# A change to a kernel

A Trainium2 kernel in raw Bass. Each change is traced through the code before it is run; then its result is given, and at the end why.

## The inputs

From the reference program:

~~~python
kernel_name = 'mk_gnn_preln_d2_gnn_r32_a3cde5'
~~~

The reference program's inputs, by name, type and shape:

~~~text
x: float32 [3125, 128]
src: int32 [100000]
dst: int32 [100000]
edge_weight: float32 [100000]
L0_gnn_ln1_g: float32 [128]
L0_gnn_ln1_b: float32 [128]
L0_gnn_W_head: float32 [128, 128]
L0_gnn_W_tail: float32 [128, 128]
L0_gnn_W_ent: float32 [128, 128]
L0_gnn_attn: float32 [1, 8, 16]
L0_gnn_ln2_g: float32 [128]
L0_gnn_ln2_b: float32 [128]
L0_gnn_W_ff1: float32 [512, 128]
L0_gnn_b_ff1: float32 [512]
L0_gnn_W_ff2: float32 [128, 512]
L0_gnn_b_ff2: float32 [128]
L1_gnn_W0: float32 [128, 128]
L1_gnn_b0: float32 [128]
L1_gnn_W1: float32 [128, 128]
L1_gnn_b1: float32 [128]
L1_gnn_W2: float32 [128, 128]
L1_gnn_b2: float32 [128]
~~~

## The kernel

This version passes the check below. Parts that the changes do not touch are left out, as marked.

~~~python
from contextlib import ExitStack
import concourse.bass as bass
from concourse import mybir
F32 = mybir.dt.float32
BF16 = mybir.dt.bfloat16
I32 = mybir.dt.int32
ALU = mybir.AluOpType
ACT = mybir.ActivationFunctionType
AX = mybir.AxisListType
P = 128
N_NODES = 3125
N_EDGES = 100000
F = 128
BN = 125
NB = N_NODES // BN
HEADS, HD = 8, 16
D_FF = 4 * F
FFC = D_FF // P
HOPS, ALPHA, SLOPE, EPS = 5, 0.15, 0.2, 1e-5
LAYERS = 3
TILES = -(-N_EDGES // P)
CHUNKS = 16
ITEM_COUNT = N_EDGES // P + NB
G = 4
SLOTS = 4
PER_ITER = G * SLOTS
ITEMS = -(-ITEM_COUNT // PER_ITER) * PER_ITER
ITERS = ITEMS // PER_ITER
GROUPS = ITERS * SLOTS
CI = ITEMS // CHUNKS
L = CI * P
GB = -(-GROUPS // P)
KB = -(-ITEMS // P)
BANK = 512
BPB = BANK // F
BANKS = -(-NB // BPB)
BIG = 1e30
PAD_ITEMS = ITEMS - ITEM_COUNT
FULL_ITERS = ITERS - PAD_ITEMS
assert PAD_ITEMS < CI and CI == ITERS
AHEAD = SLOTS - 1
TABLES = HOPS - 1
WN = 5
WINDOWS = N_NODES // WN
WPB = BN // WN
WIN_ITEM_COUNT = N_EDGES // P + WINDOWS
BG = 4
BSLOTS = SLOTS // 2
BUILD_HOPS = HOPS - 1
KW = -(-WIN_ITEM_COUNT // P)
WIN_ITEMS = KW * P
BUILD_ITERS = WIN_ITEMS // (BUILD_HOPS * BSLOTS * BG)
CELL = NB * WN
assert CELL == BN
ROW = P
WIN_SPARE = BSLOTS * BG
RING = 5
assert 1 < FULL_ITERS < BUILD_ITERS < ITERS and SLOTS == 2 * BSLOTS and BG * NB * WN <= BANK
assert WINDOWS * WN == N_NODES and WPB * WN == BN and BUILD_ITERS * BUILD_HOPS * BSLOTS * BG == WIN_ITEMS
NEXT_BANK = (5, 6, 5, 6, 7)
assert NB % RING == 0 and len(NEXT_BANK) == RING
KEY = 32
assert KEY > NB
ROUND = 1.5 * 2.0 ** 23
PROJ = [(q // 2 * BANKS + q % 2 * BPB, min(NB, q // 2 * BANKS + (BPB if q % 2 == 0 else BANKS))) for q in range(7)]
assert PROJ[0][0] == 0 and PROJ[-1][1] == NB and all(p[1] == q[0] for p, q in zip(PROJ, PROJ[1:])) and 2 * BPB - 1 == BANKS
SCANS = 4
EXP_PARTS = 3
RADIX_BITS = 6
RADIX = 1 << RADIX_BITS
SORT_PASSES = 2
assert N_NODES + BN < RADIX ** SORT_PASSES
W_SUMS = (NB + 1) * F
MASKS = 9
assert PER_ITER == CHUNKS and ITEMS % CHUNKS == 0 and CHUNKS * HEADS == P and NB * BN == N_NODES
assert W_SUMS + NB + 1 <= BANKS * BANK and BANKS < 8
def bank_buckets(k):
    return k * BPB, min(NB, (k + 1) * BPB)
PARTS = ((0, (BANKS + 1) // 2), ((BANKS + 1) // 2, BANKS))
def part_buckets(part):
    return part[0] * BPB, min(NB, part[1] * BPB)
def gnn_stack(nc, a, out):
    ctx = ExitStack()
    with ctx:
        def sb(name, shape, dt=F32):
            return ctx.enter_context(nc.sbuf_tensor(name, shape, dt))
        def sem(name):
            return ctx.enter_context(nc.semaphore(name))
        def dram(name, shape, dt=F32):
            return nc.dram_tensor(name, shape, dt, kind="Internal").ap()
        tab_he = dram("tab_he", (N_NODES, 2 * F))
        edge_fe = dram("edge_fe", (P, ITEMS, F))
        tab_f = dram("tab_f", (N_NODES, F))
        FIELDS = ("src", "dst", "edge_weight")
# ... lines 95 to 103 left out
        ps = ctx.enter_context(nc.psum_tensor("ps", [P, 8 * BANK], F32))
        def bank(k, n=BANK):
            return ps[:, k * BANK:k * BANK + n]
# ... lines 107 to 112 left out
        ex_it = sb("ex_it", [P, ITEMS, HEADS])
        bucket_row = sb("bucket_row", [1, KB * P], I32)
        stage = sb("stage", [P, SLOTS, G], I32)
# ... lines 116 to 157 left out
        U = sb("U", [P, 3 * L])
# ... lines 159 to 161 left out
        KEY_MAIN = L - P
# ... lines 163 to 165 left out
        def part(n):
            at[0] += n
            assert at[0] <= 3 * L
            return U[:, at[0] - n:at[0]]
# ... lines 170 to 177 left out
        ga = ga_flat.rearrange("p (s n) -> p s n", s=SLOTS)[:, :, 0:G * F].rearrange("p s (g f) -> p s g f", g=G)
        ffa = ga_flat[:, 0:FFC * BPB * BN].rearrange("p (c n) -> p c n", c=FFC)
        hot_flat = part(SLOTS * G * BN)
        hot = hot_flat.rearrange("p (s g f) -> p s g f", s=SLOTS, g=G)
# ... lines 182 to 195 left out
        def sort_part(*shape):
            n = shape[0] if len(shape) == 1 else shape[0] * shape[1]
            sort_at[0] += n
            assert sort_at[0] <= 2 * NB * F
            v = U[:, sort_at[0] - n:sort_at[0]]
            return v if len(shape) == 1 else v.rearrange("p (t c) -> p t c", c=shape[1])
# ... lines 202 to 217 left out
        win_tmp = [U[:, 3 * WIN_ITEMS + k * WINDOWS:3 * WIN_ITEMS + (k + 1) * WINDOWS] for k in range(3)]
        assert 4 * WIN_ITEMS <= 2 * NB * F and 3 * WIN_ITEMS + 3 * WINDOWS <= 2 * NB * F and 3 * F + 2 * D_FF <= WIN_ITEMS
        cols_at = 2 * NB * F
        assert 4 * WIN_ITEMS <= (NB + 1) * F + NB * BN
# ... lines 222 to 227 left out
        def gap_part(s_, j, n):
            gap_at[0] += s_ * j * n
            return gap_f[:, gap_at[0] - s_ * j * n:gap_at[0]].rearrange("p (s j n) -> p s j n", s=s_, j=j)
        hot_p = gap_part(2, BG, P)
        prod = gap_part(2, BG, CELL)
        win_acc = gap_part(BSLOTS, BG, ROW)
        spare0 = gap_part(1, 1, WIN_SPARE)[0:1, 0, 0, :]
        dinv_row = gap_f[:, 0:N_NODES]
        wide = WPB * ROW
        ex_flat = ex_it[:].rearrange("p i h -> p (i h)")
        ring = [ex_flat[:, 0:wide], ex_flat[:, wide:2 * wide], fe_a[:].rearrange("p b f -> p (b f)")[:, 0:wide],
                x_sb.rearrange("p b f -> p (b f)")[:, 0:wide], ga_flat[:, 0:wide]]
        def cells_of(u):
            return ring[u][0:BN].rearrange("p (w n) -> p w n", n=ROW)[:, :, 0:CELL].rearrange(
                "p w (b d) -> p w b d", b=NB)
        turned_q = hot_flat[:, 0:RING * BN].rearrange("p (u n) -> p u n", n=BN)
# ... lines 244 to 257 left out
        acc_ready = sem("acc_ready")
        acc_out = [sem(f"acc_out{u}") for u in range(BSLOTS)]
        hops_done = sem("hops_done")
        sum_link = sem("sum_link")
# ... lines 262 to 286 left out
        key_out = sem("key_out")
        key_in = sem("key_in")
        key_free = sem("key_free")
        weights_turned = sem("weights_turned")
        weights_ready = sem("weights_ready")
        staged = sem("staged")
        hots_ready = sem("hots_ready")
        hots_used = sem("hots_used")
        item_degs = sem("item_degs")
        item_degs_out = sem("item_degs_out")
        degs_ready = sem("degs_ready")
        hot_turned = sem("hot_turned")
        hot_t_out = sem("hot_t_out")
        tails_ready = sem("tails_ready")
        scaled = sem("scaled")
        stored = [sem(f"stored{k}") for k in range(SLOTS)]
        loaded = [sem(f"loaded{k}") for k in range(SLOTS)]
        edges_copied = sem("edges_copied")
        edges_sorted = sem("edges_sorted")
        order_known = sem("order_known")
        sort_masks = sem("sort_masks")
        sort_in = sem("sort_in")
        sort_counted = sem("sort_counted")
        sort_summed = sem("sort_summed")
        sort_hot = sem("sort_hot")
        sort_prefix = sem("sort_prefix")
        sort_link = sem("sort_link")
        sort_ranked = sem("sort_ranked")
        sort_begun = sem("sort_begun")
        sort_moved = sem("sort_moved")
        sort_split = sem("sort_split")
        begun = sem("begun")
        got = [sem(f"got{k}") for k in range(SLOTS)]
        zeros_set = sem("zeros_set")
        slide_set = sem("slide_set")
        scores_done = sem("scores_done")
        tails_out = sem("tails_out")
        sums_out = sem("sums_out")
        gcn_done = sem("gcn_done")
        msgs_ready = sem("msgs_ready")
        groups_done = sem("groups_done")
        step_link = sem("step_link")
        var_ready = sem("var_ready")
        std_ready = sem("std_ready")
        logs_ready = sem("logs_ready")
        h_ready = sem("h_ready")
        turned = sem("turned")
        turned_out = sem("turned_out")
        proj_done = sem("proj_done")
        proj_out = sem("proj_out")
        table_ready = sem("table_ready")
        table_out = sem("table_out")
        score_turned = sem("score_turned")
        score_out = sem("score_out")
        ends_ready = sem("ends_ready")
        ends_turned = sem("ends_turned")
        carry_ready = sem("carry_ready")
        carry_turned = sem("carry_turned")
        shifted = sem("shifted")
        exps_ready = sem("exps_ready")
        sums_known = sem("sums_known")
        sum_logs_ready = sem("sum_logs_ready")
        shares_ready = sem("shares_ready")
        exp_turned = sem("exp_turned")
        exp_out = sem("exp_out")
        ff1_done = sem("ff1_done")
        ff1_out = sem("ff1_out")
        ff2_done = sem("ff2_done")
        ff2_out = sem("ff2_out")
        x_again = sem("x_again")
        x_used = sem("x_used")
        y_out = sem("y_out")
        def staged_before(s):
            return GROUPS + AHEAD + (s - 1) * GROUPS
        def got_at(s, r, k, r0):
            if k < SLOTS - 1:
                return r * (16 * G) + 16 * G * (ITERS * s + 1)
            skipped = PAD_ITEMS * s
            if r0 < FULL_ITERS:
                return r * (16 * G) + 16 * (G * (ITERS * s + 1) - skipped)
            return r * (16 * (G - 1)) + 16 * (G * ITERS * s - skipped + FULL_ITERS + G - 1)
        def cut(*at):
            return list(zip(at[:-1], at[1:]))
        def msgs_before(s):
            return GROUPS + 1 + 2 * s * GROUPS
        def item_of(r, k, ahead=0):
            return r * PER_ITER + (k + ahead) * G
        def win_item(s, r, u, j=0):
            return r * (BSLOTS * BG) + ((s - 1) * BUILD_ITERS * BSLOTS * BG + u * BG + j)
        def steps_before(s):
            return (s - 1) * BUILD_ITERS * BSLOTS
        WIN_COUNT_AT, WIN_GATHER_AT, WIN_ROWS_AT, WIN_TURN_AT, WIN_OUT_AT = 8, 14, 22, 26, 31
        KEY_LOAD_AT, KEY_AT, KEY_AT2 = 33, 38, 40
        KEY_PER_ITER = CHUNKS // 4
        WHY_BOUNDED = "a count of the NB bounds at or below the item"
        WHY_WINDOWS = "a window or a spare row after them"
        def buckets_of(pe, i):
            _, b = nc.values_load_multi_w_load_instructions(bucket_row[0:1, bass.ds(i, G)], engines=(pe.engine,),
                                                            min_val=0, max_val=NB,
                                                            skip_runtime_bounds_check_because=WHY_BOUNDED)
            return b
        def proj_view(q, col):
            k, n = q % 2 * BPB, PROJ[q][1] - PROJ[q][0]
            return ps[0:BN, k * BANK:(k + n) * BANK].rearrange("p (k n) -> p k n", n=BANK)[:, :, col * F:(col + 1) * F]
        def turned_rows(v):
            return ps[:, (4, 6, 0)[v] * BANK:(4, 6, 0)[v] * BANK + KB * P]
        def nodes_of(table):
            return table.rearrange("(b p) f -> p b f", p=BN)
        LOADS = 3 + 3 + LAYERS + 6 + LAYERS
        block = ctx.enter_context(nc.Block())
        @block.sync
        def _(sp):
            in_rows = {n: a[n][0:TILES * P].rearrange("(p t) -> p t", p=P) for n in FIELDS}
            sp.dma_start(dst_all, in_rows["dst"]).then_inc(dst_in, 16)
            sp.dma_start(dst_next, a["dst"][1:TILES * P + 1].rearrange("(p t) -> p t", p=P)).then_inc(dst_in, 16)
            for k, n in enumerate(FIELDS):
                of = a[n] if n != "edge_weight" else a[n].bitcast(I32)
                sp.dma_start(srt[:, k, :], of[0:TILES * P].rearrange("(t e) -> t e", e=P)).then_inc(edges_copied, 16)
            sp.dma_start(h0[0:BN], nodes_of(a["x"])).then_inc(x_in, 16)
# ... lines 406 to 419 left out
            sp.wait_ge(edges_copied, 16 * 3)
            with sp.If(sp.value_load(disorder[0:1, 0:1], min_val=0, max_val=TILES * P) != 0):
                sp.dma_start(s_raw.bitcast(I32), in_rows["src"]).then_inc(sort_in, 16)
                sp.dma_start(s_digit, in_rows["edge_weight"]).then_inc(sort_in, 16)
# ... lines 424 to 446 left out
            sp.wait_ge(table_ready, 1)
            sp.dma_start(nodes_of(tab_he[:, 0:F]), na[0:BN]).then_inc(table_out, 16)
            sp.dma_start(nodes_of(tab_he[:, F:2 * F]), x_sb[0:BN]).then_inc(table_out, 16)
            for r0, r1 in cut(0, WIN_OUT_AT, *range(KEY_LOAD_AT, KEY_LOAD_AT + 5), FULL_ITERS, ITERS):
                if r0 == WIN_OUT_AT:
                    sp.wait_ge(win_known, 1)
# ... lines 453 to 461 left out
                if KEY_LOAD_AT <= r0 < KEY_LOAD_AT + 4:
                    for c in range((r0 - KEY_LOAD_AT) * KEY_PER_ITER, (r0 - KEY_LOAD_AT + 1) * KEY_PER_ITER):
                        own = item_key_d[c].rearrange("r e -> (r e)")
                        sp.dma_start(key[c * HEADS:(c + 1) * HEADS, :],
                                     own[0:KEY_MAIN].partition_broadcast(HEADS)).then_inc(key_in, 16)
                        sp.dma_start(key_last[c * HEADS:(c + 1) * HEADS, :],
                                     own[KEY_MAIN:L].partition_broadcast(HEADS)).then_inc(key_in, 16)
                with sp.Fori(r0, r1) as r:
                    for k in range(SLOTS):
                        sp.wait_ge(got[k], got_at(0, r, k, r0))
                        sp.dma_start(edge_fe[:, bass.ds(item_of(r, k), G), :],
                                     ga_wide[:, k, :, F:2 * F]).then_inc(stored[k], 16)
            sp.wait_ge(shares_ready, EXP_PARTS)
            for k in range(SLOTS):
                sp.wait_ge(stored[k], 16 * (ITERS + (k == SLOTS - 1)))
            with sp.Fori(0, ITERS) as r:
                for k in range(SLOTS):
                    sp.wait_ge(groups_done, r * SLOTS + (k + 1))
                    sp.dma_start(ga[:, k], edge_fe[:, bass.ds(item_of(r, k), G), :]).then_inc(loaded[k], 16)
            for u in range(BSLOTS):
                sp.sem_inc(acc_out[u], 16 * BG)
            sp.wait_ge(targets_ready, 1)
            for n in range(HOPS):
                if n:
                    with sp.Fori(0, BUILD_ITERS) as r:
                        for u in range(BSLOTS):
                            _, to = nc.values_load_multi_w_load_instructions(
                                target[0:1, bass.ds(win_item(n, r, u), BG)], engines=(sp.engine,), min_val=0,
                                max_val=WINDOWS + WIN_SPARE - 1, skip_runtime_bounds_check_because=WHY_WINDOWS)
                            sp.wait_ge(acc_ready, r * BSLOTS + (steps_before(n) + u + 2))
                            for j in range(BG):
                                sp.dma_start(adj[:, bass.ds(to[j], 1), :].rearrange("p w c -> p (w c)"),
                                             win_acc[:, u, j, :]).then_inc(acc_out[u], 16)
                if n < HOPS - 1:
                    for k in range(BANKS):
                        b0, b1 = bank_buckets(k)
                        sp.wait_ge(sums_out, n * BANKS + k + 1)
                        sp.dma_start(nodes_of(tab_f)[:, b0:b1], na[0:BN, b0:b1]).then_inc(table_out, 16)
            for u in range(BSLOTS):
                sp.wait_ge(acc_out[u], 16 * BG * (BUILD_HOPS * BUILD_ITERS + 1))
            sp.wait_ge(dinv_ready, 1)
            sp.dma_start(dinv_d.rearrange("(b p) -> p b", p=BN), dinv[0:BN],
                         allow_slow_non_contiguous=True).then_inc(dinv_out, 16)
            buckets_d = adj[:, 0:WINDOWS, :].rearrange("p (q w) c -> p q (w c)", q=NB)
            def load_bucket(u, q):
                sp.dma_start(ring[u], buckets_d[:, bass.ds(q, 1), :].rearrange("p q c -> p (q c)")
                             ).then_inc(adj_in[u], 16)
            sp.wait_ge(hops_done, 1)
# ... lines 510 to 517 left out
            for n in range(LAYERS):
                last = n == LAYERS - 1
                if not last:
                    passes = [(0, NB // RING - 1, RING), (NB // RING - 1, NB // RING, RING - NB)]
                else:
                    passes = [(0, NB // RING - 1, RING)]
                for r0, r1, ahead in passes:
                    with sp.Fori(r0, r1) as r:
                        for u in range(RING):
                            sp.wait_ge(conv_done, r * RING + (n * NB + u + 1))
                            load_bucket(u, r * RING + (u + ahead))
            for k in range(BANKS):
                b0, b1 = bank_buckets(k)
# ... lines 531 to 535 left out
        def _(pool):
# ... lines 537 to 548 left out
                      allow_small_or_imprecise_dtypes=True).then_inc(masks_set, 1)
            pool.iota(grp_i[:, 0, :].rearrange("p (k g) -> p k g", g=G), pattern=[[G * P, GB], [1, G]],
                      base=G * (P - 1), channel_multiplier=-G).then_inc(masks_set, 1)
            pool.memset(slide[:], 0.0).then_inc(masks_set, 1)
            pool.wait_ge(masks_set, MASKS)
            pool.memset(slide[:, P - 1:P], 1.0).then_inc(slide_set, 1)
            pool.wait_ge(order_known, 1)
            with pool.If(pool.value_load(disorder[0:1, 0:1], min_val=0, max_val=TILES * P) != 0):
                pool.iota(s_iota, pattern=[[1, RADIX]], base=0, channel_multiplier=0,
                          allow_small_or_imprecise_dtypes=True).then_inc(sort_masks, 1)
                pool.memset(s_lower, 1.0).then_inc(sort_masks, 1)
                pool.wait_ge(sort_masks, 2)
                pool.affine_select(out=s_lower, in_=s_lower, compare_op=ALU.is_gt, fill=0.0, base=0,
                                   pattern=[[1, P]], channel_multiplier=-1).then_inc(sort_masks, 1)
                for n in range(SORT_PASSES):
                    with pool.Fori(0, TILES) as r:
                        pool.wait_ge(sort_ranked, r + (n * TILES + 1))
                        pool.sem_inc(sort_begun, 1)
                        pool.indirect_dma_start(packed[n], bass.IndirectOffsetOnAxis(
                            ap=s_rank[:, 3:4].bitcast(I32), axis=0), s_move, None).then_inc(sort_moved, 16)
                pool.wait_ge(sort_moved, 16 * TILES * SORT_PASSES)
            pool.wait_ge(edges_sorted, 1)
            pool.wait_ge(tiles_known, 1)
            tiles = srt.rearrange("t n e -> t (n e)")
            for k in range(KB):
                pool.indirect_dma_start(row_all[:, k, :], None, tiles,
                                        bass.IndirectOffsetOnAxis(ap=item_t[:, k:k + 1], axis=0)).then_inc(rows_in, 16)
            def gather_pass(before, table, to, r0=0, r1=ITERS):
                with pool.Fori(r0, r1) as r:
                    for k in range(SLOTS):
                        pool.wait_ge(staged, r * SLOTS + (before + k + 1))
                        pool.sem_inc(begun, 1)
                        for j in range(G - (k == SLOTS - 1 and r0 >= FULL_ITERS)):
                            pool.indirect_dma_start(
                                to[:, k, j, :], None, table,
                                bass.IndirectOffsetOnAxis(ap=stage[:, k, j:j + 1], axis=0)).then_inc(got[k], 16)
            pool.wait_ge(table_out, 2 * 16)
            gather_pass(0, tab_he, ga_wide, 0, WIN_GATHER_AT)
            pool.wait_ge(win_known, 1)
            for k in range(KW):
                pool.indirect_dma_start(win_all[:, k, :].bitcast(I32), None, tiles,
                                        bass.IndirectOffsetOnAxis(ap=win_t[:, k:k + 1], axis=0)).then_inc(win_rows_in, 16)
            for r0, r1 in cut(WIN_GATHER_AT, FULL_ITERS, ITERS):
                gather_pass(0, tab_he, ga_wide, r0, r1)
            links = [0]
            def chain(ins):
                links[0] += 1
                ins.then_inc(pool_link, 1)
                pool.wait_ge(pool_link, links[0])
            g = nc.gpsimd
            pool.wait_ge(wrow_in, 16)
            pool.wait_ge(exp_out, -(-CI // BPB))
            chain(g.memset(win_acc, 0.0))
            chain(g.memset(win_same[:, 0:1], 0.0))
            chain(g.tensor_tensor(win_same[:, 1:], wrow[:, :-1], wrow[:, 1:], ALU.subtract))
            chain(g.tensor_tensor(win_same[:, 1:], win_same[:, 1:],
                                  ones[:, 0:1].to_broadcast([P, WIN_ITEMS - 1]), ALU.add))
            chain(g.iota(spare0, pattern=[[1, WIN_SPARE]], base=WINDOWS, channel_multiplier=0,
                         allow_small_or_imprecise_dtypes=True))
            spares = spare0.unsqueeze(1).to_broadcast([1, WIN_ITEMS // WIN_SPARE, WIN_SPARE])
            of_steps = [x_.rearrange("o (i s) -> o i s", s=WIN_SPARE) for x_ in (wrow[0:1], wtmp, target[:])]
            chain(g.tensor_tensor(of_steps[1], of_steps[0], spares, ALU.subtract))
            chain(g.tensor_tensor(wrow[0:1, :-1], win_same[0:1, 1:], wtmp[:, :-1], ALU.mult))
            chain(g.tensor_copy(wrow[0:1, WIN_ITEMS - 1:], wtmp[:, WIN_ITEMS - 1:]))
            chain(g.tensor_tensor(wtmp, wtmp, wrow[0:1], ALU.subtract))
            chain(g.tensor_tensor(of_steps[1], of_steps[1], spares, ALU.add))
            g.tensor_copy(target[:], wtmp).then_inc(targets_ready, 1)
            for s in range(1, HOPS):
                pool.wait_ge(table_out, 16 * (2 + s * BANKS))
                for r0, r1 in cut(0, FULL_ITERS, ITERS):
                    gather_pass(staged_before(s), tab_f, ga, r0, r1)
        @block.scalar
        def _(act):
            def std(n, part=(0, BANKS)):
                c0, c1 = part_buckets(part)
                act.wait_ge(var_ready, n)
                nc.scalar.activation(stat[0:BN, 2, c0:c1], stat[0:BN, 1, c0:c1], ACT.Sqrt).then_inc(std_ready, 1)
            def turn_out(n, part):
                for k in range(*part):
                    b0, b1 = bank_buckets(k)
                    act.wait_ge(turned, n * BANKS + k + 1)
                    nc.scalar.copy(hT[:, b0 * BN:b1 * BN], bank(k, (b1 - b0) * BN)).then_inc(turned_out, 1)
            def stage_group(r, k, ahead=0):
                to = (k + ahead) % SLOTS
                nc.scalar.copy(stage[:, to, :], src_it[:, bass.ds(item_of(r, k, ahead), G)]).then_inc(staged, 1)
            def stage_pass(s):
                with act.Fori(0, ITERS) as r:
                    for k in range(SLOTS):
                        act.wait_ge(groups_done, r * SLOTS + (s * GROUPS + k + 1))
                        stage_group(r, k)
            std(1)
# ... lines 640 to 657 left out
            nc.scalar.activation(log_deg[0:BN], log_deg[0:BN], ACT.Ln).then_inc(logs_ready, 1)
            def score_groups(r0, r1):
                with act.Fori(r0, r1) as r:
                    for k in range(SLOTS):
                        act.wait_ge(hot_turned, r * SLOTS + (k + 1))
                        nc.scalar.copy(hot_t[:, k % 2], bank(k % 2)[0:BN].rearrange("p (g e) -> p g e", g=G)
                                       ).then_inc(hot_t_out, 1)
                        act.wait_ge(scores_done, r * SLOTS + (SLOTS + k))
                        act.wait_ge(stored[(k + AHEAD) % SLOTS], r * 16 + 16)
                        stage_group(r, k, AHEAD)
            score_groups(0, WIN_TURN_AT)
            for n in range(4):
                act.wait_ge(win_turned, n + 1)
                nc.scalar.copy(win_to[n], ps[:, 4 * BANK:4 * BANK + WIN_ITEMS].rearrange("p (k e) -> p k e", e=P)
                               ).then_inc(win_cols, 1)
            score_groups(WIN_TURN_AT, ITERS)
            act.wait_ge(key_free, 1)
            act.wait_ge(win_out, 64)
# ... lines 676 to 728 left out
        def _(pe):
            def clear(banks):
                for k in banks:
                    nc.tensor.matmul(bank(k), zeros[:, 0:P], zeros[:], start=True, stop=False, skip_group_check=True)
            def sum_pass(s):
                for r0, r1 in ((0, BUILD_ITERS), (BUILD_ITERS, ITERS)) if s else ((0, ITERS),):
                    sum_groups(s, r0, r1, s > 0 and r0 == 0)
            def sum_groups(s, r0, r1, building):
                with pe.Fori(r0, r1) as r:
                    for k in range(SLOTS):
                        if building and k % 2 == 0:
                            u = k // 2
                            pe.wait_ge(prod_ready, r * BSLOTS + (steps_before(s) + u + 1))
                            pe.wait_ge(acc_ready, r * BSLOTS + (steps_before(s) + u + 1))
                            for j in range(BG):
                                mm = nc.tensor.matmul(ps[:, 7 * BANK + j * CELL:7 * BANK + (j + 1) * CELL],
                                                      hot_p[:, u, j, :], prod[:, u, j, :], start=True, stop=True)
                            mm.then_inc(cell_sums, 1)
                        buckets = buckets_of(pe, item_of(r, k))
                        pe.wait_ge(msgs_ready, r * (2 * SLOTS) + (msgs_before(s) + 2 * (k + 1)))
                        for j, b in enumerate(buckets):
                            if s == 1:
# ... lines 751 to 753 left out
                            mm = nc.tensor.matmul(ps[0:BN, bass.ds(b * F, F)], hot[:, k, j, :], ga[:, k, j, :],
                                                  start=False, stop=False, skip_group_check=True)
                        mm.then_inc(groups_done, 1)
            def turn(n, rows_, part):
                pe.wait_ge(h_ready, len(PARTS) * n + PARTS.index(part) + 1)
                for k in range(*part):
                    b0, b1 = bank_buckets(k)
                    for b in range(b0, b1):
                        t = nc.tensor.transpose(bank(k)[:, (b - b0) * BN:(b - b0 + 1) * BN], rows_[0:BN, b, :],
                                                ident[0:BN, 0:BN])
                    t.then_inc(turned, 1)
# ... lines 765 to 829 left out
            pe.wait_ge(bucket_in, 16)
            def score_groups(r0, r1):
                with pe.Fori(r0, r1) as r:
                    for k in range(SLOTS):
                        pe.wait_ge(msgs_ready, r * SLOTS + (k + 1))
                        for j in range(G):
                            t = nc.tensor.transpose(bank(k % 2)[0:BN, j * P:(j + 1) * P], hot[:, k, j, :], ident[:])
# ... lines 837 to 860 left out
            score_groups(WIN_TURN_AT, ITERS)
            pe.wait_ge(scores_done, SLOTS + GROUPS)
            by_chunk = ex_it[:].rearrange("p (j c) h -> p j (c h)", c=CHUNKS)
            for n in range(-(-CI // BPB)):
# ... lines 865 to 926 left out
            def next_product(n, r, u):
                pe.wait_ge(conv_out, r * RING + (n * NB + u + 1))
                if n or u >= 2:
                    pe.wait_ge(next_out, r * RING + (n * NB + u - 1))
                nc.tensor.matmul(bank(NEXT_BANK[u], F)[0:BN], turned_q[:, u, :],
                                 w_gcn[:, n + 1, :] if n < LAYERS - 1 else ident[:],
                                 start=True, stop=True).then_inc(next_done, 1)
            for n in range(LAYERS):
                rows_ = (nb_, na)[n % 2]
                if n:
                    pe.wait_ge(next_out, n * NB)
                with pe.Fori(0, NB // RING) as r:
                    for u in range(RING):
                        pe.wait_ge(loops_in, r * RING + (n * NB + u + 1))
                        cells = cells_of(u)
                        for b in range(NB):
                            mm = nc.tensor.matmul(bank(u, BN).rearrange("p (w d) -> p w d", d=WN), rows_[0:BN, b, :],
                                                  cells[:, :, b, :], start=(b == 0), stop=(b == NB - 1))
                        mm.then_inc(conv_done, 1)
                        if u:
                            next_product(n, r, u - 1)
                    next_product(n, r, RING - 1)
        @block.vector
        def _(dve):
            count = [0]
            def link(ins):
                count[0] += 1
                ins.then_inc(dve_link, 1)
                dve.wait_ge(dve_link, count[0])
            v = nc.vector
            def tt(to, x, y, op):
                link(v.tensor_tensor(to, x, y, op))
            def layernorm(to, x, scratch, n, part=(0, BANKS)):
                c0, c1 = part_buckets(part)
                to, x, scratch = (y[0:BN, c0:c1] for y in (to, x, scratch))
                mean, var, dev, inv = (stat[0:BN, k, c0:c1] for k in range(4))
                link(v.tensor_reduce(mean, x, AX.X, ALU.add))
                link(v.tensor_scalar(mean, mean, 1.0 / F, None, ALU.mult))
                tt(to, x, over_f(mean), ALU.subtract)
                tt(scratch, to, to, ALU.mult)
                link(v.tensor_reduce(inv, scratch, AX.X, ALU.add))
                v.tensor_scalar(var, inv, 1.0 / F, EPS, ALU.mult, ALU.add).then_inc(var_ready, 1)
                dve.wait_ge(std_ready, n)
                link(v.reciprocal(inv, dev))
                tt(to, to, over_f(inv), ALU.mult)
            def over_f(x):
                return x.unsqueeze(2).to_broadcast([BN, x.shape[1], F])
            def over_nodes(k, n=NB):
                return rowvec[0:BN, k:k + 1, :].to_broadcast([BN, n, F])
            def onehots(to, r, k, ahead=0):
                return v.tensor_tensor(to[:, (k + ahead) % SLOTS],
                                       dloc[:, bass.ds(item_of(r, k, ahead), G)].unsqueeze(2).to_broadcast([P, G, BN]),
                                       iota_bn.unsqueeze(1).to_broadcast([P, G, BN]), ALU.is_equal)
            def message_pass(s):
                for r0, r1 in cut(0, 1, FULL_ITERS, BUILD_ITERS, ITERS) if s else cut(0, ITERS):
                    if s and r0 == BUILD_ITERS:
                        build_sums(s, BUILD_ITERS - 1, BSLOTS - 1)
                    message_groups(s, r0, r1, s > 0 and r0 < BUILD_ITERS)
                dve.wait_ge(groups_done, SLOTS + (s + 1) * GROUPS)
            def build_factors(s, r, u):
                i = win_item(s, r, u)
                v.tensor_tensor(hot_p[:, u], win_p[:, bass.ds(i, BG)].unsqueeze(2).to_broadcast([P, BG, P]),
                                iota_p[:].unsqueeze(1).to_broadcast([P, BG, P]), ALU.is_equal)
                for j in range(BG):
                    i = win_item(s, r, u, j)
                    ins = v.tensor_scalar(prod[:, u, j, :], iota_bn, win_b[:, bass.ds(i, 1)], win_w[:, bass.ds(i, 1)],
                                          ALU.is_equal, ALU.mult)
                ins.then_inc(prod_ready, 1)
            def build_sums(s, r, u):
                dve.wait_ge(cell_sums, r * BSLOTS + (steps_before(s) + u + 1))
                dve.wait_ge(acc_out[u], r * (16 * BG) + 16 * BG * ((s - 1) * BUILD_ITERS + 1))
                for j in range(BG):
                    before = win_acc[:, u, j - 1, 0:CELL] if j else win_acc[:, (u - 1) % BSLOTS, BG - 1, 0:CELL]
                    ins = v.scalar_tensor_tensor(
                        out=win_acc[:, u, j, 0:CELL], in0=before,
                        scalar=win_same[:, bass.ds(win_item(s, r, u, j), 1)],
                        in1=ps[:, 7 * BANK + j * CELL:7 * BANK + (j + 1) * CELL], op0=ALU.mult, op1=ALU.add)
                    if j < BG - 1:
                        ins.then_inc(sum_link, 1)
                        dve.wait_ge(sum_link, r * (BSLOTS * (BG - 1)) + ((steps_before(s) + u) * (BG - 1) + j + 1))
                ins.then_inc(acc_ready, 1)
                dve.wait_ge(acc_ready, r * BSLOTS + (steps_before(s) + u + 2))
            def message_groups(s, r0, r1, building):
                with dve.Fori(r0, r1) as r:
                    for k in range(SLOTS):
                        if building and k % 2 == 0:
                            build_factors(s, r, k // 2)
                            if k or r0:
                                build_sums(s, r if k else r - 1, (k // 2 - 1) % BSLOTS)
                        if s == 0:
                            dve.wait_ge(loaded[k], r * 16 + 16)
                        else:
                            dve.wait_ge(got[k], got_at(s, r, k, r0))
                        onehots(hot, r, k).then_inc(msgs_ready, 1)
                        i = item_of(r, k)
                        rows_ = ga[:, k].rearrange("p g (h d) -> p (g h) d", h=HEADS)
                        by = ex_it[:, bass.ds(i, G), :].rearrange("p g h -> p (g h)").unsqueeze(2).to_broadcast(
                            [P, G * HEADS, HD])
                        v.tensor_tensor(rows_, rows_, by, ALU.mult).then_inc(msgs_ready, 1)
            def sort_edges():
                sort_count = [0]
                def chain(ins):
                    sort_count[0] += 1
                    ins.then_inc(sort_link, 1)
                    dve.wait_ge(sort_link, sort_count[0])
                dve.wait_ge(sort_in, 32)
                chain(v.memset(edges, 0.0))
                chain(v.tensor_copy(edges[:, :, 0], s_raw.bitcast(I32)))
                chain(v.tensor_copy(edges[:, :, 1], dst_allf))
                chain(v.tensor_copy(edges[:, :, 2], s_digit))
                dve.wait_ge(sort_masks, 3)
                for n in range(SORT_PASSES):
                    if n:
                        dve.wait_ge(sort_in, 32 + 16 * n)
                    chain(v.tensor_copy(s_raw.bitcast(I32), edges[:, :, 1]))
                    chain(v.tensor_scalar(s_raw.bitcast(I32), s_raw.bitcast(I32), *(
                        (RADIX - 1, None, ALU.bitwise_and) if n == 0 else (RADIX_BITS, None, ALU.arith_shift_right))))
                    chain(v.tensor_copy(s_digit, s_raw.bitcast(I32)))
                    for d in range(RADIX):
                        chain(v.tensor_scalar(s_raw, s_digit, float(d), 0.0, ALU.is_lt, ALU.add,
                                              accum_out=s_count[:, d:d + 1]))
                    dve.sem_inc(sort_counted, 1)
                    dve.wait_ge(sort_summed, n + 1)
                    chain(v.tensor_copy(s_base, bank(0, RADIX)))
                    steps, before = [0], sort_count[0]
                    STEPS = 8 + 4 * (n == 0)
                    with dve.Fori(0, TILES) as r:
                        def step(ins):
                            steps[0] += 1
                            ins.then_inc(sort_link, 1)
                            dve.wait_ge(sort_link, r * STEPS + (before + steps[0]))
                        v.tensor_tensor(s_hot, s_iota, s_digit[:, bass.ds(r, 1)].to_broadcast([P, RADIX]),
                                        ALU.is_equal).then_inc(sort_hot, 1)
                        step(v.tensor_copy(s_move, edges[:, bass.ds(r, 1), :].rearrange("p t c -> p (t c)")))
                        dve.wait_ge(sort_prefix, r + (n * TILES + 1))
                        step(v.tensor_tensor(s_tmp, s_base, bank(1, RADIX), ALU.add))
# ... lines 1063 to 1066 left out
                        if n == 0:
# ... lines 1068 to 1075 left out
                            step(v.tensor_copy(s_rank[:, 3:4].bitcast(I32), s_rank[:, 1:2]))
                        else:
                            step(v.tensor_copy(s_tmp[:, 0:1], s_rank[:, 0:1]))
                            step(v.tensor_copy(s_rank[:, 3:4].bitcast(I32), s_rank[:, 0:1]))
                        dve.sem_inc(sort_ranked, 1)
                        dve.wait_ge(sort_moved, r * 16 + 16 * (n * TILES + 1))
                    assert steps[0] == STEPS, steps
                    sort_count[0] = before + STEPS * TILES
                dve.wait_ge(sort_in, 32 + 16 * SORT_PASSES)
                chain(v.tensor_copy(s_raw.bitcast(I32), edges[:, :, 0]))
# ... lines 1086 to 1104 left out
            dve.wait_ge(order_known, 1)
            with dve.If(dve.value_load(disorder[0:1, 0:1], min_val=0, max_val=TILES * P) != 0):
                sort_edges()
            link(v.tensor_copy(thr_i[:], small[:, 0:NB + 1]))
# ... lines 1109 to 1116 left out
            link(v.scalar_tensor_tensor(out=item_f[:, 0, :], in0=item_f[:, 1, :], scalar=float(CI),
                                        in1=item_f[:, 2, :], op0=ALU.mult, op1=ALU.add))
            tt(ge[:], item_f[:, 0, :].unsqueeze(2).to_broadcast([P, KB, NB]),
               thr[:, 2, 0:NB].unsqueeze(1).to_broadcast([P, KB, NB]), ALU.is_ge)
            link(v.tensor_reduce(item_f[:, 1, :], ge[:], AX.X, ALU.add))
            tt(item_f[:, 2, :], item_f[:, 0, :], item_f[:, 1, :], ALU.subtract)
# ... lines 1123 to 1130 left out
            by_group = [P, GB * G, NB]
            tt(grp_hot[:], grp_f[:, 0, :].unsqueeze(2).to_broadcast(by_group),
               thr[:, 2, 0:NB].unsqueeze(1).to_broadcast(by_group), ALU.is_ge)
            link(v.tensor_reduce(grp_f[:, 1, :], grp_hot[:], AX.X, ALU.add))
            tt(grp_hot[:], grp_f[:, 1, :].unsqueeze(2).to_broadcast(by_group),
               thr[:, 0, 0:NB].unsqueeze(1).to_broadcast(by_group), ALU.is_equal)
            dve.wait_ge(weights_turned, 1)
            v.tensor_copy(w_qkv[:], bank(0, 3 * F)).then_inc(weights_ready, 1)
# ... lines 1139 to 1182 left out
            link(v.tensor_copy(attn_ps, rowvec[:, ATTN, :]))
            onehots(hot, 0, 0).then_inc(msgs_ready, 1)
            def score_groups(r0, r1):
                with dve.Fori(r0, r1) as r:
                    for k in range(SLOTS):
                        onehots(hot, r, k, 1).then_inc(msgs_ready, 1)
                        heads = ga_wide[:, k, :, 0:F]
                        dve.wait_ge(got[k], got_at(0, r, k, r0))
                        dve.wait_ge(tails_ready, r * SLOTS + (k + 1))
                        v.tensor_tensor(heads, heads, bank(2 + k % 2).rearrange("p (g f) -> p g f", g=G),
# ... lines 1193 to 1256 left out
            score_groups(FULL_ITERS, ITERS)
            dve.wait_ge(scores_done, SLOTS + GROUPS)
            for k in range(SLOTS):
                dve.wait_ge(stored[k], 16 * (ITERS + (k == SLOTS - 1)))
            dve.sem_inc(key_free, 1)
            dve.wait_ge(score_out, -(-CI // BPB))
            def scan_carried(n, to, gaps, data, last, back, summing=False):
# ... lines 1264 to 1283 left out
                if summing:
                    link(v.tensor_scalar(cut, cut, -1.0, 1.0, ALU.mult, ALU.add))
                    v.tensor_tensor(to_col, cut, run, ALU.mult).then_inc(carry_ready, 1)
                else:
                    v.scalar_tensor_tensor(out=to_col, in0=cut, scalar=-BIG, in1=run, op0=ALU.mult,
# ... lines 1289 to 1369 left out
            def add_loops(n, r, u):
                dve.wait_ge(adj_in[u % RING], r * 16 + 16 * (n * (NB // RING) + u // RING + 1))
                own = cells_of(u % RING)[:, :, bass.ds(r * RING + u, 1), :].rearrange("p w b d -> p w (b d)")
                v.tensor_tensor(own, own, ident[0:BN, 0:BN].rearrange("p (w d) -> p w d", d=WN),
                                ALU.add).then_inc(loops_in, 1)
            def scale_bucket(n, r, u):
                dve.wait_ge(conv_done, r * RING + (n * NB + u + 1))
                v.tensor_tensor(turned_q[:, u, :], bank(u, BN), dinv_row[:, bass.ds(r * (RING * BN) + u * BN, BN)],
                                ALU.mult).then_inc(conv_scaled, 1)
            def next_rows(n, r, u):
                dve.wait_ge(next_done, r * RING + (n * NB + u + 1))
                to = (na, nb_)[n % 2][0:BN, bass.ds(r * RING + u, 1), :].rearrange("p b f -> p (b f)")
                if n < LAYERS - 1:
                    ins = v.tensor_scalar(to, bank(NEXT_BANK[u], F)[0:BN], dinv[0:BN, bass.ds(r * RING + u, 1)], None,
                                          ALU.mult)
                else:
                    ins = v.tensor_tensor(to, bank(NEXT_BANK[u], F)[0:BN],
                                          h0[0:BN, bass.ds(r * RING + u, 1), :].rearrange("p b f -> p (b f)"), ALU.add)
                ins.then_inc(next_out, 1)
# ... lines 1389 to 1399 left out
_EDGE = {"src": 0, "dst": N_NODES + BN, "edge_weight": 0}
def kernel(**inputs):
# ... lines 1402 to 1406 left out
    for name, value in inputs.items():
# ... lines 1408 to 1411 left out
        args[name] = nc.dram_tensor("in_" + name, x.shape, mybir.dt.from_np(x.dtype), kind="ExternalInput").ap()
    out = nc.dram_tensor("out_0", (N_NODES, F), F32, kind="ExternalOutput").ap()
# ... lines 1414 to 1417 left out
~~~

## The check

Each version is built for the chip and then run in the instruction-level simulator with its race detector on. The run must end, and the outputs must be finite and agree with the reference within bounds. A version can fail by a data race, a semaphore race, a deadlock, NaN or inf, wrong values, a read of memory that it has not written, or a refusal by the build. The simulator fills memory that was never written with NaN and refuses most reads of bytes that still belong to an earlier tile.

## Change 1, to the kernel above

~~~diff
--- before.py
+++ after.py
@@ -978,10 +978,13 @@
                                        dloc[:, bass.ds(item_of(r, k, ahead), G)].unsqueeze(2).to_broadcast([P, G, BN]),
                                        iota_bn.unsqueeze(1).to_broadcast([P, G, BN]), ALU.is_equal)
             def message_pass(s):
-                for r0, r1 in cut(0, 1, FULL_ITERS, BUILD_ITERS, ITERS) if s else cut(0, ITERS):
-                    if s and r0 == BUILD_ITERS:
-                        build_sums(s, BUILD_ITERS - 1, BSLOTS - 1)
-                    message_groups(s, r0, r1, s > 0 and r0 < BUILD_ITERS)
+                if s == 0:
+                    first_hop()
+                else:
+                    onehots(hot, 0, 0).then_inc(msgs_ready, 1)
+                    build_factors(s, 0, 0)
+                    for r0, r1 in cut(0, FULL_ITERS, BUILD_ITERS - 1, BUILD_ITERS, ITERS - 1, ITERS):
+                        message_groups(s, r0, r1)
                 dve.wait_ge(groups_done, SLOTS + (s + 1) * GROUPS)
             def build_factors(s, r, u):
                 i = win_item(s, r, u)
@@ -1006,23 +1009,34 @@
                         dve.wait_ge(sum_link, r * (BSLOTS * (BG - 1)) + ((steps_before(s) + u) * (BG - 1) + j + 1))
                 ins.then_inc(acc_ready, 1)
                 dve.wait_ge(acc_ready, r * BSLOTS + (steps_before(s) + u + 2))
-            def message_groups(s, r0, r1, building):
+            def weigh(r, k):
+                rows_ = ga[:, k].rearrange("p g (h d) -> p (g h) d", h=HEADS)
+                by = ex_it[:, bass.ds(item_of(r, k), G), :].rearrange("p g h -> p (g h)").unsqueeze(2).to_broadcast(
+                    [P, G * HEADS, HD])
+                v.tensor_tensor(rows_, rows_, by, ALU.mult).then_inc(msgs_ready, 1)
+            def first_hop():
+                with dve.Fori(0, ITERS) as r:
+                    for k in range(SLOTS):
+                        dve.wait_ge(loaded[k], r * 16 + 16)
+                        onehots(hot, r, k).then_inc(msgs_ready, 1)
+                        weigh(r, k)
+            def message_groups(s, r0, r1):
                 with dve.Fori(r0, r1) as r:
                     for k in range(SLOTS):
-                        if building and k % 2 == 0:
-                            build_factors(s, r, k // 2)
-                            if k or r0:
-                                build_sums(s, r if k else r - 1, (k // 2 - 1) % BSLOTS)
-                        if s == 0:
-                            dve.wait_ge(loaded[k], r * 16 + 16)
-                        else:
-                            dve.wait_ge(got[k], got_at(s, r, k, r0))
-                        onehots(hot, r, k).then_inc(msgs_ready, 1)
-                        i = item_of(r, k)
-                        rows_ = ga[:, k].rearrange("p g (h d) -> p (g h) d", h=HEADS)
-                        by = ex_it[:, bass.ds(i, G), :].rearrange("p g h -> p (g h)").unsqueeze(2).to_broadcast(
-                            [P, G * HEADS, HD])
-                        v.tensor_tensor(rows_, rows_, by, ALU.mult).then_inc(msgs_ready, 1)
+                        dve.wait_ge(got[k], got_at(s, r, k, r0))
+                        weigh(r, k)
+                        if k < SLOTS - 1 or r1 < ITERS:
+                            r_, k_ = (r, k + 1) if k < SLOTS - 1 else (r + 1, 0)
+                            dve.wait_ge(groups_done, r * SLOTS + (s * GROUPS + k + 2))
+                            gathers = G - (k_ == SLOTS - 1 and r0 >= FULL_ITERS)
+                            ahead = 16 * G if k == SLOTS - 1 else 0
+                            dve.wait_ge(got[k_], got_at(s, r, k_, r0) + ahead - 16 * (gathers - 1))
+                            onehots(hot, r, k, 1).then_inc(msgs_ready, 1)
+                        if r0 < BUILD_ITERS and k % 2 == 0:
+                            build_sums(s, r, k // 2)
+                        elif r0 < BUILD_ITERS and (k < SLOTS - 1 or r1 < BUILD_ITERS):
+                            dve.wait_ge(got[k_], got_at(s, r, k_, r0) + ahead - 16 * (gathers - 2))
+                            build_factors(s, r_, k_ // 2)
             def sort_edges():
                 sort_count = [0]
                 def chain(ins):
~~~

### Trace

1. Hunks in order.
- `message_pass`: s=0 calls `first_hop`. s≥1 issues `onehots(hot, 0, 0)` and `build_factors(s, 0, 0)`, then loops over cut(0, FULL_ITERS, BUILD_ITERS-1, BUILD_ITERS, ITERS-1, ITERS). Touches `hot`, `hot_p`, `prod`, `msgs_ready`, `prod_ready`.
- `weigh` and `first_hop`: the multiply of `ga` by `ex_it`, and the old s=0 loop, moved into functions.
- - `message_groups`: one-hots are made one group ahead behind new waits on `groups_done` and `got[k_]`; `build_sums` stays at even k but moves behind `weigh`, `build_factors` moves to odd k behind another `got[k_]` wait.

2. Constants. ITEM_COUNT = 781+25 = 806, ITEMS = 816, ITERS = 51, GROUPS = 204, PAD_ITEMS = 10, FULL_ITERS = 41. WIN_ITEM_COUNT = 1406, KW = 11, WIN_ITEMS = 1408, BUILD_ITERS = 1408/32 = 44. The cut is (0,41), (41,43), (43,44), (44,50), (50,51); each is non-empty.

3. `msgs_ready`. PE waits `r * (2 * SLOTS) + (msgs_before(s) + 2 * (k + 1))`, so group g needs base+2(g+1). The prologue gives 1, the `weigh` of group 0 gives 2, the next one-hots 3, the `weigh` of group 1 gives 4. After the `weigh` of g the count is 2g+2, with one-hots g already issued ahead of it on the same strict FIFO queue. The last group (r=50, k=3) makes no further one-hots, so the pass ends at 408 = 2*GROUPS. The count agrees.

4. Is slot (k+1)%4 of `hot` free when rewritten? SP loads group g of pass 0 after `groups_done` ≥ g+1, and the pass ends at `SLOTS + (s + 1) * GROUPS`, so the count carries an offset of 4. The new wait is s*204+g+2, which means g-2 groups of this pass are done, indices 0 to g-3. The slot for g+1 was last read by g-3. At g=3 the value is s*204+5: group 0 is done, and slot 0 is rewritten. At g=0 the previous pass's final wait covers it, as it covers the prologue. `dve.wait_ge(groups_done, r * SLOTS + (s * GROUPS + k + 2))` closes the question.

5. Build steps. Step t=(r,u) gets its factors at (r,1) for u=1, at (r-1,3) for u=0, or in the prologue for t=0. Sums run at k=0 (u=0) and k=2 (u=1). r=0: factors 0, sums 0 at k=0, factors 1 at k=1, sums 1 at k=2, factors 2 at k=3. At r=42, k=3 the factors for r=43, u=0 are made, because r1=43<44. At r=43, k=3, r1=44 skips them. That makes 88 steps per pass, all inside the loops, so removing the trailing `build_sums` loses nothing.
Reuse of `hot_p[:, u]` and `prod[:, u]`: factors t follow sums t-1, whose `cell_sums` wait shows that PE finished t-1, and therefore t-2. Bank 7: PE writes step t only after `acc_ready` has counted sums t-1, and sums read it after `cell_sums`. The group sums use banks 0 to 6. The DMA out of `win_acc` is still guarded by `acc_out[u]`, with base 64 and 64 per trip.

6. Can DVE and PE wait on each other? `build_sums` at (r,0) waits for the cell matmuls that PE issues before group (r,0). PE reaches them after group (r-1,3), whose two messages DVE has already issued. Sums (r,1) at k=2 follow group (r,1), weighed earlier. The `groups_done` wait at g needs group g-3, whose factors and earlier sums are done: at (5,1) it needs (4,2), with factors from (4,1) and sums from (4,0). Gathers for g+1 need stage g+1, which ACT makes after g-3 as well. No cycle is found.

7. Indices. `onehots(hot, r, k, 1)` at r=49, k=3 starts at item 800. At r=50 only k=0 to 2 look ahead, up to item 812. `win_item` for r+1=43 is the last trip. `ahead` and `gathers` are Python values set whenever the `elif` is taken, since k<3 or r1<44 implies the earlier `if`. The operands are the old ones in new places, so engine and memory legality does not change.

8. `first_hop` keeps the `loaded[k]` wait before each write and read, with the old order and increments.

9. The `got` values. For k<3 one pass adds 64 per trip, and `got_at` is the full count of group (r,k). At s=1, r=0, k=0: k_=1, full value 64*52 = 3328, base 3264. The first wait is 3328-48 = 3280, base+16. At k=1 the second wait on `got[2]` is 3328-32 = 3296, base+32. For k_=3 at r≥41 gathers is 3, and full-32 is again base+16. For k=3, `ahead`=64 moves to the next trip's slot 0. Every value is arithmetically the count of one or two gathers.

10. Which increments meet base+16? Pool issues, without a wait between them, `for j in range(G - ...)`: `pool.indirect_dma_start(to[:, k, j, :], ...).then_inc(got[k], 16)`. Four DMAs are in flight on one semaphore. Does one queue order their completions? The Trainium skill's "DMA: Bandwidth & Descriptors" says SWDGE posts one increment from each of 16 engines that finish independently, and that with two DMAs in flight on one semaphore a lower threshold can be reached by a mixture of both. So base+16 can be met by parts of j=0 and of j=1 to 3, and base+32 likewise. The old waits always took the whole batch, 64 or 48, which only all the increments together can meet.

11. Does memory depend on the partial count? The one-hots read `dloc` and write `hot`, ordered by `groups_done`; `build_factors` is ordered by `build_sums`. `weigh` reads `ga[:, k]` only after `dve.wait_ge(got[k], got_at(s, r, k, r0))`, the full batch. So no data race and no wrong value follows. The wait itself is still one that different increments can meet. It occurs first in pass s=1, trip 0, k=0, on `got[1]`.

12. Could the detector accept it, by treating one Pool queue as completing in order, or by applying its rule only where data hangs on the wait? The printed lines do not settle that. The printed passing code keeps one semaphore per slot for `got`, `stored`, `loaded`, `acc_out` and `adj_in`; the waits traced on `got` and `acc_out` always take full batches, so nothing traced shows a partial batch count being tolerated. The omitted lines of `kernel` and `sum_groups` do not change this.

13. Weighing. Counts, slot reuse, bank 7 and indices all close, and no deadlock is found. The one fault is the wait for base+16 (and base+32) on a semaphore that four unordered gathers raise, met on every schedule that reaches pass 1. The forecast is a semaphore race there; the remaining chance of a pass lies in a detector that orders DMAs of one queue.

Verdict before the run: it fails with a semaphore race (chance of passing: 40 in 100).

### Result

The version failed with a semaphore race.

~~~text
SemaphoreRace: DVE (I-13327) waits for semaphore $187 got1 >= 3280, which can be met by Pool (I-1488) (incremented it to 3280) and also by Pool (I-1497) (incremented it to 3328): on hardware the wait may pass after either.
~~~

## Trying a fix

Step 10 found it: got1 >= 3280 is base 3264 plus 16, where full is 3328; I-1488 and I-1497 are unordered gathers. Both early waits guard no operand, so both go: `groups_done` frees `hot`, `cell_sums` frees the factors, and `weigh` keeps its full wait.

~~~diff
--- before.py
+++ after.py
@@ -1029,12 +1029,8 @@
                             r_, k_ = (r, k + 1) if k < SLOTS - 1 else (r + 1, 0)
                             dve.wait_ge(groups_done, r * SLOTS + (s * GROUPS + k + 2))
-                            gathers = G - (k_ == SLOTS - 1 and r0 >= FULL_ITERS)
-                            ahead = 16 * G if k == SLOTS - 1 else 0
-                            dve.wait_ge(got[k_], got_at(s, r, k_, r0) + ahead - 16 * (gathers - 1))
                             onehots(hot, r, k, 1).then_inc(msgs_ready, 1)
                         if r0 < BUILD_ITERS and k % 2 == 0:
                             build_sums(s, r, k // 2)
                         elif r0 < BUILD_ITERS and (k < SLOTS - 1 or r1 < BUILD_ITERS):
-                            dve.wait_ge(got[k_], got_at(s, r, k_, r0) + ahead - 16 * (gathers - 2))
                             build_factors(s, r_, k_ // 2)
             def sort_edges():
~~~

The remaining waits on `got` take whole batches, and in the hops the next batch on a slot is staged only after its group is summed. One-hots stay one group ahead, and `msgs_ready` and `prod_ready` keep their counts. Without the early waits the Vector engine can run further ahead, but `groups_done` and `cell_sums` still bound it. The main risk is a second fault in the new build order that the first one hid, such as the `r + 1` index; none was found. Chance of passing: 88 in 100.

The patched version passed the check.

The run confirms that nothing in the simulated kernel needed the two early waits, and that the `r + 1` index builds; the patched version was not run on a chip. The patch cures the fault: every wait on `got` printed in `message_groups` now takes a whole batch. It gives up the pacing of `onehots` and `build_factors` by the next group's first and second gathers. One-hots one group ahead and the new build order stay.

## Why change 1 failed

The rule that decides the case comes from the Trainium skill's DMA page: completions are independent, and DMAs in flight on one semaphore can mix, so a threshold inside their batch names none of them. Before the change each printed wait on `got` took the whole batch, and in the hops a slot was staged again only after its group was summed.

By the code only the checker objects: `onehots` and `build_factors` read no gathered rows, `groups_done` and `build_sums` guard their outputs, and `weigh` waits for the full batch. On a chip (not run) an early pass would shift timing only.

The trace in hindsight. The trace's forecast was right, with the right cause, and steps 9 to 11 decided it. The first result settles step 12's doubt: the checker does not order the increments of these gathers of one Pool queue on one semaphore, and it objects even where no data hangs on the wait. Step 11's claim that no data depends on the partial count rests on printed lines and stands; the patched version, which passed without those waits, agrees with it.

To carry over. When a wait on a semaphore raised by several DMAs in flight is lowered from the whole batch to part of it, check whether more than one of those DMAs can meet the value, even if the wait only paces work.
